# A change to a kernel

A Trainium2 kernel in raw Bass. Each change is traced through the code before it is run; then its result is given, and at the end why.

## The inputs

From the reference program:

~~~python
kernel_name = 'mk_vit_tower_d2_tok_img768_r4_1eecf5'
~~~

The reference program's inputs, by name, type and shape:

~~~text
x: float32 [64, 3, 96, 96]
L0_tok_g1: float32 [36, 768]
L0_tok_W: float32 [192, 768]
L0_tok_b: float32 [192]
L0_tok_g2: float32 [36, 192]
L0_attn_w_qkv: float32 [192, 576]
L0_attn_b_qkv: float32 [576]
L0_attn_scale: float32 [12]
L0_attn_w_proj: float32 [192, 192]
L0_attn_b_proj: float32 [192]
L0_ffn_Wqk: float32 [192, 384]
L0_ffn_bqk: float32 [384]
L0_ffn_Wv: float32 [3, 192, 64]
L0_ffn_bv: float32 [3, 64]
L0_ffn_conv_w: float32 [64, 1, 3]
L0_ffn_conv_b: float32 [64]
L0_ffn_glob: float32 [4, 64]
L0_ffn_pos_bias: float32 [64, 64]
L0_ffn_Wg1: float32 [192, 32]
L0_ffn_bg1: float32 [32]
L0_ffn_Wg2: float32 [32, 3]
L0_ffn_bg2: float32 [3]
L0_ffn_Wp: float32 [192, 192]
L0_ffn_bp: float32 [192]
L1_attn_Wq: float32 [192, 192]
L1_attn_bq: float32 [192]
L1_attn_Wk: float32 [192, 192]
L1_attn_bk: float32 [192]
L1_attn_Wv: float32 [192, 192]
L1_attn_bv: float32 [192]
L1_attn_rel_table: float32 [255, 192]
L1_attn_Wpk: float32 [192, 192]
L1_attn_bpk: float32 [192]
L1_attn_Wpq: float32 [192, 192]
L1_attn_bpq: float32 [192]
L1_attn_Wo: float32 [192, 192]
L1_attn_bo: float32 [192]
L1_ffn_gate_w: float32 [192, 4]
L1_ffn_gate_b: float32 [4]
L1_ffn_gate_center: float32 [4]
L1_ffn_w1: float32 [4, 192, 768]
L1_ffn_b1: float32 [4, 768]
L1_ffn_w2: float32 [4, 768, 192]
L1_ffn_b2: float32 [4, 192]
~~~

## The kernel

This version passes the check below. Parts that the changes do not touch are left out, as marked.

~~~python
from contextlib import ExitStack
import numpy as np
import concourse.bass as bass
from concourse import mybir
F32 = mybir.dt.float32
U32 = mybir.dt.uint32
BF16 = mybir.dt.bfloat16
ALU = mybir.AluOpType
ACT = mybir.ActivationFunctionType
AX = mybir.AxisListType.X
B, CH, IMG, PS = 64, 3, 96, 16
NTOK = (IMG // PS) ** 2
FEAT = CH * PS * PS
KF = FEAT // 128
C = 192
HC = C // 2
H, D = 12, 16
GI = 3
TT = GI * NTOK
NT = 2 * -(-B // (2 * GI))
BP = NT * GI
NP = NT // 2
# ... lines 23 to 47 left out
    ("before", TT), ("id_high", NT), ("id_low", NT), ("tile_at", NM), ("row_no", TM)]
# ... lines 49 to 57 left out
    at, out = 0, {}
# ... lines 59 to 66 left out
def build(nc, x_in, tok_in, w_in, moe_in, rel2, rel3, xn_rows, h_rows, out):
    ctx = ExitStack()
    with ctx:
        def sb(name, shape, dtype=F32):
            return ctx.enter_context(nc.sbuf_tensor(name, shape, dtype))
        names = """tok_first tok_consts w_first w_consts w_late side_tables moe_weights load_x0 load_x1 xg_ready ssq_ready tok_ps
# ... lines 73 to 77 left out
            row_max centred exped row_sum row_max1 centred1 exped1 row_sum1 pn_ready pt_ps pT_ready o_ps oT_ready y_ps
# ... lines 79 to 87 left out
        sem = {n: ctx.enter_context(nc.semaphore(n)) for n in names}
# ... lines 89 to 105 left out
        xnT_a = sb("xnT_a", [HC + 1, 2, 2, TT])
# ... lines 107 to 114 left out
        xnT_b = sb("xnT_b", [HC + 1, 2, 2, TT])
        xnT_c = sb("xnT_c", [HC + 1, 2, 2, TT])
# ... lines 117 to 122 left out
        oT = sb("oT", [HC + 1, 2, 2, TT])
# ... lines 124 to 198 left out
        tile_id = view(q_flat, sort_at, TT, NT * NM).bitcast(BF16)\
            .rearrange("p (t d m) -> p t d m", t=NT, d=2)
        cnt = view(q_flat, sort_at, TT, 2, NE * NT)
        place = view(q_flat, sort_at, TT, NE * NT)
        e_tiles = view(q_flat, sort_at, TT, NE)
        e_start = view(q_flat, sort_at, TT, NE)
        spot = view(q_flat, sort_at, TT, NT)
        spot_in = view(q_flat, sort_at, TT, NT)
        id_low = view(q_flat, sort_at, 128, NM)
        id_sum = view(q_flat, sort_at, 128, NM)
        id_hole = view(q_flat, sort_at, 128, NM)
        mx = view(k_flat, moe_at, 128, 2, C)
        mh = view(k_flat, moe_at, 128, 2, C)
        my = view(k_flat, moe_at, 128, 2, C)
        mxT = view(k_flat, moe_at, HC + 1, 2, 2, TM)
        w1_now = tail[0:HC + 1, 0:2 * 2 * HID].rearrange("p (u c n) -> p u c n", u=2, c=2)
        tail_at[0] = 2 * 2 * HID
        hidT = view(tail, tail_at, 128, 2, HID)
        ps = ctx.enter_context(nc.psum_tensor("ps", [128, 8, 512], F32))
        def bk(n):
            return ps[:, n, :]
        def bank(u, n):
            return ps[:, 4 * u + n, :]
        def c1(u, n, rows=TT):
            return col[0:rows, u, n:n + 1]
        wt = tokw("wt").rearrange("p (k n) -> p k n", k=KF)
        ident = tokw("ident")
        load_x = [sem["load_x0"], sem["load_x1"]]
        got_x, got_h, put = ([sem["%s%d" % (n, u)] for u in range(2)] for n in ("got_x", "got_h", "put"))
        KINDS = (0, 1, 2, 4)
        GATE, GATE_P = 17, 6
        stats, mean, rstd_in, rstd, xn_s, xnT_ps, xnT_s = (
            {k: sem["%s%d" % (n, k)] for k in KINDS}
            for n in ("stats", "mean", "rstd_in", "rstd", "xn", "xnT_ps", "xnT"))
        norm_at = {0: 16, 1: 64, 2: 64, 4: 64}
# ... lines 234 to 240 stand in the diff
        high_terms_at = rel_flat[NT * TT * 8 * NTOK:NT * TT * 12 * NTOK].rearrange("(m x) -> m x", x=4 * NTOK)
        saved = rel3.rearrange("(p t) r x -> p (t r x)", t=2)[:, 0:HC * 2 * 2 * TT].rearrange("p (q x) -> p q x", q=HC)
        v_at = HC * 2 * 2 * TT
        v_saved_at = rel3.rearrange("(p t) r x -> p (t r x)", t=2)[:, v_at:v_at + TT * 2 * C]\
            .rearrange("p (t c) -> p t c", t=TT)
        def tiles_of(i):
            return bass.ds(i * 2, 2)
        def pair_cols(n):
            return col[0:TT, :, n:n + 1]
        block = ctx.enter_context(nc.Block())
        def plain(eng):
            eng.nop(nofuse=True)
        @block.sync
        def _(sp):
            sp.dma_start(x_sb[:, 0, :], x_in[0]).then_inc(load_x[0], 16)
            sp.dma_start(tokc[:, 0:TOK_FIRST], tok_in[:, 0:TOK_FIRST]).then_inc(sem["tok_first"], 16)
            sp.dma_start(x_sb[:, 1, :], x_in[1]).then_inc(load_x[1], 16)
            sp.dma_start(tokc[:, TOK_FIRST:TOK_USED], tok_in[:, TOK_FIRST:TOK_USED]).then_inc(sem["tok_consts"], 16)
            at_mask, at_scale = W_AT["head_mask"][0], W_AT["head_scale"][0]
            for u in range(2):
                rows = slice(64 * u, 64 * u + 64)
                sp.dma_start(head_cols[rows, :], w_in[0:64, at_mask:at_mask + 6]).then_inc(sem["side_tables"], 16)
                sp.dma_start(scale_cols[rows, 1, :], w_in[32:96, at_scale:at_scale + 2])\
                    .then_inc(sem["side_tables"], 16)
            sp.dma_start(scale_cols[0:96, 0, :], w_in[0:96, at_scale:at_scale + 2]).then_inc(sem["side_tables"], 16)
            sp.dma_start(scale_cols[96:128, 0, :], w_in[0:32, at_scale:at_scale + 2])\
                .then_inc(sem["side_tables"], 16)
            def load_pixels(i, u):
                before = (i - 1) * 2 + u
                sp.wait_ge(sem["xg_ready"], before + 1)
                plain(sp)
                sp.wait_ge(sem["ssq_ready"], GI * (before + 1))
                plain(sp)
                sp.dma_start(x_sb[:, u, :], x_in[i * 2 + u]).then_inc(load_x[u], 16)
            def store_v(i, s):
# ... lines 276 to 286 left out
            def save_norm(i):
                sp.wait_ge(xnT_s[2], i + 1)
                plain(sp)
                sp.dma_start(saved[i], xnT_c[0:HC].rearrange("p u c t -> p (u c t)")).then_inc(sem["xnT_saved"], 16)
# ... lines 291 to 324 left out
            def load_norm(i, first=False):
# ... lines 326 to 328 left out
                sp.dma_start(xnT_a[0:HC].rearrange("p u c t -> p (u c t)"), saved[i]).then_inc(sem["load_xnT"], 16)
            def load_terms(i, first=False):
# ... lines 331 to 333 left out
                for n, (table, lo, hi) in enumerate(((low_terms_at, 0, 8 * NTOK), (high_terms_at, 8 * NTOK, 12 * NTOK))):
# ... lines 335 to 377 left out
        def _(pe):
            def project_tokens(dst, lhs, weights):
                for c in range(2):
                    rows = HC + c
# ... lines 382 to 384 left out
            def project_features(dst, weights, lo, n, rhs):
                for c in range(2):
                    rows = HC + c
# ... lines 388 to 390 left out
            def project_wide(dst, weights, lo, n, both):
                for c in range(2):
                    rows = HC + c
# ... lines 394 to 396 left out
            def project_halves(dst, weights, both):
                for c in range(2):
                    rows = HC + c
# ... lines 400 to 411 left out
            def embed(i, u, lo=0, hi=KF):
                t = i * 2 + u
                pe.wait_ge(sem["xg_ready"], t + 1)
                for k in range(lo, hi):
                    nc.tensor.matmul(bk(u)[0:TT, 0:C], xg[:, u, k * TT:(k + 1) * TT],
                                     wt[:, k, :], start=(k == 0), stop=(k == KF - 1))
                if hi < KF:
                    return
                pe.wait_ge(sem["ssq_ready"], GI * (t + 1))
                nc.tensor.matmul(bk(u)[0:TT, C:C + GI], tokw("pixel_mean"), ssq[:, u, :],
                                 start=True, stop=True).then_inc(sem["tok_ps"], 1)
            def embed_square(i):
                for u in range(2):
                    pe.wait_ge(sem["ysum_ready"], i * 2 + u + 1)
                    last = nc.tensor.matmul(bk(u)[0:TT, C:C + 1], tokw("same_image")[0:TT, :],
                                            c1(u, 2), start=True, stop=True)
                last.then_inc(sem["rms2_ps"], 1)
            def transpose_norm(k, i, n=None):
                pe.wait_ge(xn_s[k], i * 2 + 2)
                for u in range(2):
                    for c in range(2):
                        at = (2 * u + c) * TT
                        last = nc.tensor.transpose(bk(norm_bank[k] if n is None else n)[0:HC, at:at + TT],
                                                   norm_out[k][:, u, c * HC:(c + 1) * HC], ident[0:TT, 0:TT])
                last.then_inc(xnT_ps[k], 1)
            def front_v(weights, n, sides=(0, 1)):
                for u in sides:
                    last = project_tokens(bk(n)[0:TT, u * C:(u + 1) * C], xnT_a[:, u], weights)
                last.then_inc(sem["v_ps"], 1) if 1 in sides else None
            def scores(at):
                pe.wait_ge(sem["qz_ready"], at + 1)
                pe.wait_ge(sem["kblk_ready"], at + 1)
                for m in range(3):
                    for b in range(GI):
                        i0, j0 = b * TT, b * NTOK
                        for s in range(2):
                            rows = slice(64 * s, 64 * s + 64)
                            q, k = (qz2, kblk2) if m == 2 else (qz[:, m], kblk[:, m])
                            dst = bk(4 + s)[0:TT, m * 144:(m + 1) * 144].rearrange("p (h j) -> p h j", h=4)
                            last = nc.tensor.matmul(dst, q[rows, i0:i0 + TT], k[rows, :, j0:j0 + NTOK],
                                                    start=(b == 0), stop=(b == GI - 1))
                last.then_inc(sem["s_ps"], 1)
            def turn(at, banks):
                pe.wait_ge(sem["pn_ready"], at + 1)
                for n in range(12):
                    u, k = n // 6, n % 6
                    group = k // 2 * 6 + u * 2 + k % 2 if k < 4 else u * 6 + k
                    last = nc.tensor.transpose(bk(banks[n // 4])[0:SLOT, n % 4 * TT:(n % 4 + 1) * TT],
# ... lines 460 to 481 stand in the diff
                pe.wait_ge(xnT_s[1], i + 1)
                project_wide(bk(7)[0:GH, 0:2 * TT], slab("fg1"), 0, GH, xnT_b).then_inc(sem["f_g1_ps"], 1)
                for n, name in enumerate(("fq", "fk")):
                    project_halves(bk(2 + n)[:, 2 * TT:3 * TT], slab(name), xnT_b)
                if logits is not None:
                    ffn_logits(i, logits)
                project_wide(bk(2)[:, 0:2 * TT], slab("fq"), 0, 128, xnT_b).then_inc(sem["f_q_ps"], 1)
                project_wide(bk(3)[:, 0:2 * TT], slab("fk"), 0, 128, xnT_b).then_inc(sem["f_qk_ps"], 1)
            def ffn_gate_v(i, n=None):
                pe.wait_ge(sem["f_g1_ready"], i + 1)
                for u in range(2):
                    project_tokens(bk(7)[0:TT, u * C:(u + 1) * C], xnT_b[:, u], slab("fv"))
                    if u == 0 and n is not None:
                        embed_square(n)
                for u in range(2):
                    last = nc.tensor.matmul(bk(7)[0:TT, 2 * C + u * E0:2 * C + (u + 1) * E0], f_g1T[:, u, :],
                                            w("fg2")[0:GH + 1, :], start=True, stop=True)
                last.then_inc(sem["f_v_ps"], 1)
            def ffn_logits(i, n):
                pe.wait_ge(sem["f_g1_ready"], i + 1)
                for u in range(2):
                    last = nc.tensor.matmul(bk(n)[0:TT, 2 * C + u * E0:2 * C + (u + 1) * E0], f_g1T[:, u, :],
                                            w("fg2")[0:GH + 1, :], start=True, stop=True)
                last.then_inc(sem["f_l_ps"], 1)
            def ffn_v(i):
                for u in range(2):
                    last = project_tokens(bk(7)[0:TT, u * C:(u + 1) * C], xnT_b[:, u], slab("fv"))
                last.then_inc(sem["f_v_ps"], 1)
            def ffn_scores(i):
                pe.wait_ge(sem["f_copied"], i + 1)
                pe.wait_ge(sem["f_conv_ready"], i + 1)
                for m in range(3):
                    for e in range(2):
                        rows = slice(64 * e, 64 * e + 64)
                        q, k = (f_q2, f_k2) if m == 2 else (f_q[:, m], f_k[:, m])
# ... lines 517 to 520 left out
                pe.wait_ge(sem["f_pn"], i + 1)
                for n in range(2 * E0):
                    last = nc.tensor.transpose(bk(first_bank + n // E0)[0:TT, n % E0 * TT:(n % E0 + 1) * TT],
                                               pr[:, n * TT:(n + 1) * TT], ident[0:TT, 0:TT])
                last.then_inc(sem["f_pt_ps"], 1)
            def ffn_values(i):
                pe.wait_ge(sem["f_pT"], i + 1)
                for u in range(2):
                    for e in range(E0):
                        lo, at = HD0 * (e % 2), (2 * u + e // 2) * TT
                        block = 3 * u + 2 if e == 2 else 3 * e + u
                        last = nc.tensor.matmul(bk(6)[lo:lo + HD0, at:at + TT], f_v[:, u, e * HD0:(e + 1) * HD0],
                                                pT[:, block, :], start=True, stop=True)
                last.then_inc(sem["f_o_ps"], 1)
            def ffn_out(i):
                pe.wait_ge(sem["f_oT"], i + 1)
                for u in range(2):
                    nc.tensor.matmul(bk(6)[0:TT, u * C:(u + 1) * C], f_oT[:, u, 0, :], w("fpa"),
                                     start=True, stop=False)
                    last = nc.tensor.matmul(bk(6)[0:TT, u * C:(u + 1) * C], f_oT[0:HD0 + 1, u, 1, :],
                                            w("fpb")[0:HD0 + 1, :], start=False, stop=True)
                last.then_inc(sem["f_y_ps"], 1)
            def keep_clock(n, count):
                for _ in range(count):
                    nc.tensor.matmul(bk(n)[:, 0:432], ident, tokw("wt")[:, 0:432], start=True, stop=True)
            def step(n, a, b, c, first=False):
                if b is not None:
                    if c is not None:
                        pe.wait_ge(sem["f_copied"], c + 1)
                        pe.wait_ge(sem["f_v_copied"], c + 1)
                    else:
                        keep_clock(7, 2)
                    turn(b, TURN0)
                if c is not None:
                    if a is not None:
                        pe.wait_ge(sem["rms2_in"], a + 1)
# ... lines 557 to 563 stand in the diff
                        keep_clock(3, 1)
                if b is not None:
                    if c is not None and not first:
                        pe.wait_ge(sem["l1_q_stored"], c)
                    project_out(b, slab("o0"), 4)
                if a is not None:
                    pe.wait_ge(xnT_s[0], a + 1)
                    project_heads("q0", "k0", 6, 7, xnT_a, sem["q_ps"], sem["k_ps"])
                    front_v(slab("v0"), V0)
                if c is not None:
                    if b is not None:
                        pe.wait_ge(sem["h1"], b + 1)
                    if not first:
# ... lines 577 to 586 stand in the diff
                    embed(n, 0)
                if c is not None:
                    pe.wait_ge(sem["f_v_copied"], c + 1)
                    if a is not None:
                        pe.wait_ge(sem["qz_ready"], a + 1)
                    ffn_values(c)
                if b is not None:
                    if a is not None:
                        pe.wait_ge(sem["kblk_ready"], a + 1)
                    transpose_norm(1, b)
                if a is not None:
                    if b is not None and c is None:
                        pe.wait_ge(sem["h1"], b + 1)
                    scores(a)
                if c is not None:
                    ffn_out(c)
                if n is not None:
                    embed(n, 1)
                if a is not None and b is None:
                    keep_clock(7, 3)
                if b is not None:
                    if a is not None:
                        pe.wait_ge(sem["v_copied"], a + 1)
                    ffn_project(b)
                if c is not None and n is not None:
                    transpose_norm(2, c)
                if b is not None:
                    ffn_gate_v(b, n)
                if n is not None and b is None:
                    embed_square(n)
                if c is not None and n is not None:
                    pe.wait_ge(xnT_s[2], c + 1)
                    if a is not None:
                        pe.wait_ge(sem["biased"], a + 1)
                    project_heads("q1", "k1", 4, 5, xnT_c, sem["l1_q_ps"], sem["l1_k_ps"])
            def finish(b, c, d):
                pe.wait_ge(sem["f_copied"], c + 1)
                pe.wait_ge(sem["h2"], d + 1)
                pe.wait_ge(sem["biased"], b + 1)
# ... lines 626 to 632 stand in the diff
                pe.wait_ge(xnT_s[2], d + 1)
                project_heads("q1", "k1", 4, 5, xnT_c, sem["l1_q_ps"], sem["l1_k_ps"])
                keep_clock(3, 1)
                pe.wait_ge(sem["f_v_copied"], c + 1)
                transpose_norm(1, b)
                keep_clock(3, 1)
                pe.wait_ge(sem["f_biased"], 2 * c + 1)
                ffn_project(b, 1)
                pe.wait_ge(sem["l1_k_stored"], c)
                ffn_turn(c)
                pe.wait_ge(sem["f_logits"], b + 1)
                ffn_scores(b)
                ffn_values(c)
                ffn_v(b)
                ffn_out(c)
                for n, (name, table) in enumerate((("pk", "relrevT"), ("pq", "relT"))):
                    at = 2 * n * REL
                    project_features(bk(2)[0:128, at:at + REL], slab(name), 0, 128, slab(table))
                    for u in range(2):
                        last = project_features(bk(2)[64 * u:64 * u + 64, at + REL:at + 2 * REL], slab(name), 128, 64,
                                                slab(table))
                last.then_inc(sem["relT_ps"], 1)
                keep_clock(3, 2)
                ffn_turn(b, 0)
                keep_clock(3, 1)
                pe.wait_ge(sem["f_v_copied"], b + 1)
                transpose_norm(2, c, 7)
                pe.wait_ge(sem["h2"], c + 1)
                ffn_values(b)
                pe.wait_ge(xnT_s[2], c + 1)
                project_head("q1", 4, xnT_c, sem["l1_q_ps"])
                ffn_out(b)
                project_head("k1", 5, xnT_c, sem["l1_k_ps"])
                keep_clock(3, 2)
                transpose_norm(2, b)
                keep_clock(3, 1)
# ... lines 669 to 676 left out
            embed(0, 0)
            embed(0, 1)
# ... lines 679 to 732 left out
                    pe.wait_ge(sem["rel_high"], 6)
                pe.wait_ge(sem["rel_dve"], 6 + max(0, g - 1))
                low_terms(4 * ((g + 1) % 2), q_flat, pk_pairs, g)
            for g in range(6):
                pe.wait_ge(sem["rel_dve"], 6 + 5 + g)
                high_terms(4 * ((g + 1) % 2), qT_high, pk_pairs, g)
            pe.wait_ge(sem["rel_dve"], 18)
            def gate_product(c):
                pe.wait_ge(xnT_s[4], c + 1)
                for u in range(2):
                    last = project_tokens(bk(1)[0:TT, u * NE:(u + 1) * NE], xnT_b[:, u], slab("gate"))
                last.then_inc(sem["gate_ps"], 1)
            def step1(a, b, c, n=None, idle=0):
                if a is not None:
                    if b is not None:
                        pe.wait_ge(sem["biased2"], a)
                    scores(NP + a)
                    keep_clock(3, idle)
                if b is not None:
                    if a is None:
                        pe.wait_ge(sem["biased2"], NP)
                    elif c is not None:
                        pe.wait_ge(sem["choice_step"], c)
                    turn(NP + b, TURN1 if a is not None else TURN1_LAST)
                if n is not None:
                    pe.wait_ge(sem["load_xnT"], n * 16 + 16)
                    pe.wait_ge(sem["v_copied"], NP + n)
                    front_v(slab("v1"), V1, (0,))
                elif b is not None:
                    pe.wait_ge(sem["v_copied"], 2 * NP)
                    keep_clock(V1, 1)
                if c is not None:
                    pe.wait_ge(xnT_s[4], c)
                    if a is not None:
                        transpose_norm(4, c)
# ... lines 768 to 774 stand in the diff
                    if a is not None:
                        gate_product(c)
                    else:
                        if b is None:
                            keep_clock(V1, 3)
                        transpose_norm(4, c)
                    pe.wait_ge(sem["h3"], c + 1)
                if b is not None:
                    project_out(NP + b, slab("o1"), 7)
                if c is not None and a is None:
                    if b is None:
                        keep_clock(V1, 1)
                    pe.wait_ge(sem["choice_step"], c)
                    gate_product(c)
            step1(0, None, None)
            pe.wait_ge(sem["load_xnT"], 16)
            front_v(slab("v1"), V1)
            pe.wait_ge(sem["load_xnT"], 32)
            pe.wait_ge(sem["v_copied"], NP + 1)
            front_v(slab("v1"), V1)
            step1(1, 0, None, 2, 2)
            step1(2, 1, 0, 3)
            with pe.Fori(1, NP - 3) as i:
                step1(i + 2, i + 1, i, i + 3)
            step1(NP - 1, NP - 2, NP - 3)
            step1(None, NP - 1, NP - 2)
            step1(None, None, NP - 1)
            pe.wait_ge(sem["onehot"], 1)
            pe.wait_ge(sem["fills_ready"], 2)
            oh_all = oh.rearrange("p t e -> p (t e)")
            pe.wait_ge(sem["prefix_ready"], 4)
            nc.tensor.matmul(bk(2)[0:cells, 0:TT], oh_all, ones[0:TT, 0:TT], start=True, stop=True)\
                .then_inc(sem["count_ps"], 1)
            nc.tensor.matmul(bk(0)[0:TT, 0:cells], w("before")[0:TT, :], oh_all, start=True, stop=False)
            pe.wait_ge(sem["count_ready"], 1)
            nc.tensor.matmul(bk(0)[0:TT, 0:cells], count_rows, prefix[:, 0:cells], start=False, stop=True)
# ... lines 811 to 821 left out
            def turn_x(p, u):
                k = p * 2 + u
                pe.wait_ge(got_x[u], (p + 1) * 16)
                for c in range(2):
                    last = nc.tensor.transpose(bank(u, 2)[0:HC, c * TM:(c + 1) * TM],
                                               mx[:, u, c * HC:(c + 1) * HC], ident)
                last.then_inc(sem["x_turned_ps"], 1)
            def hidden(p, u):
# ... lines 830 to 832 left out
                for m in range(KH):
                    for c in range(2):
                        last = nc.tensor.matmul(bank(u, m // 3)[:, m % 3 * TM:(m % 3 + 1) * TM],
                                                w1_now[0:HC + c, u, c, m * 128:(m + 1) * 128],
                                                mxT[0:HC + c, u, c, :], start=(c == 0), stop=(c == 1))
# ... lines 838 to 877 left out
        def _(dve):
# ... lines 879 to 927 left out
            V.memset(xnT_a[HC:HC + 1], 1.0)
            V.memset(xnT_b[HC:HC + 1], 1.0)
            V.memset(xnT_c[HC:HC + 1], 1.0)
            V.memset(oT[HC:HC + 1], 1.0)
# ... lines 932 to 1097 left out
            def finish(b, c, d):
# ... lines 1099 to 1113 left out
                for n, pairs in enumerate((pk_pairs, pq_pairs)):
# ... lines 1115 to 1292 left out
            for d, digit in enumerate(("id_high", "id_low")):
# ... lines 1294 to 1313 left out
            V.memset(mxT[HC:HC + 1], 1.0).then_inc(sem["x_turned"], 1)
            def copy_x(p, u, first=False):
# ... lines 1316 to 1319 left out
                V.tensor_copy(mxT[0:HC, u], bank(u, 2)[0:HC, 0:2 * TM].rearrange("p (c t) -> p c t", c=2))\
                    .then_inc(sem["x_turned"], 1)
            def copy_weights(p, u, e, first=False):
# ... lines 1323 to 1325 left out
                V.tensor_copy(w1_now[:, u], w1[0:HC + 1, bass.ds(e, 1)].rearrange("p e c n -> p (e c) n"))\
# ... lines 1327 to 1361 left out
            add_bias(NP - 2, 1, e1)
            add_bias(NP - 1, 0, e2)
        @block.scalar
        def _(act):
            A = nc.scalar
            def copy_norm(k, i, n=None):
                act.wait_ge(xnT_ps[k], i + 1)
                A.activation(norm_outT[k][0:HC], bk(norm_bank[k] if n is None else n)[0:HC, 0:4 * TT]
                             .rearrange("p (u c t) -> p u c t", u=2, c=2), ACT.Copy).then_inc(xnT_s[k], 1)
            def copy_v(at, n, s, first=False):
                act.wait_ge(sem["v_ps"], at + 1)
                if not first:
                    act.wait_ge(sem["v_saved"], at * 16)
                A.activation(v_rows[s], bk(n)[0:TT, 0:2 * C], ACT.Copy).then_inc(sem["v_copied"], 1)
            def spread_v(at, s):
                act.wait_ge(sem["v_loaded"], 16 * (at + 1))
                for h in range(2):
                    cols = slice(16 * h, 16 * h + 16)
                    last = A.activation(vblk[64 * h:64 * h + NTOK, :, cols],
                                        v_sides[s].rearrange("p (g x) -> p g x", x=2 * D)[:, :, cols], ACT.Copy)
                last.then_inc(sem["vblk_ready"], 1)
            def diagonal(q):
                return q.rearrange("p u (b x) -> p u b x", b=GI)[:, :, :, 0:NTOK]
            q2_diagonal = qz2[:].rearrange("p (b x) -> p b x", b=GI)[:, :, 0:NTOK]
            def exponentials(at, scale):
                act.wait_ge(sem["centred"], at + 1)
                A.activation(pr_a[:], sc_a[:], ACT.Exp, scale=scale).then_inc(sem["exped"], 1)
            def exponentials1(i):
                for s in range(2):
                    part = slice(s * H * NTOK, (s + 1) * H * NTOK)
                    act.wait_ge(sem["centred1"], 2 * i + 1 + s)
                    A.activation(pr_a[:, part], sc_a[:, part], ACT.Exp, scale=1.0 / (3.0 * D) ** 0.5)\
                        .then_inc(sem["exped1"], 1)
            def copy_turned(at, n, banks):
                act.wait_ge(sem["pt_ps"], 3 * at + n + 1)
# ... lines 1397 to 1406 stand in the diff
                    src = x_sb[:, u, :].rearrange("p (k b n) -> p k b n", k=KF, b=GI)[:, :, b, :]
                    A.activation(squares[:, u, b, :].rearrange("p (k n) -> p k n", k=KF), src, ACT.Square,
                                 accum_out=ssq[:, u, b:b + 1]).then_inc(sem["ssq_ready"], 1)
            def square_embedded(i, u):
                act.wait_ge(sem["y_ready"], i * 2 + u + 1)
                A.activation(y_squares[:, u, :], y_sb[:, u, :], ACT.Square,
                             accum_out=c1(u, 2)).then_inc(sem["ysum_ready"], 1)
            def copy_q(i):
                act.wait_ge(sem["q_ps"], i + 1)
                A.activation(diagonal(qz[:]), bk(6)[:, 0:2 * TT].rearrange("p (u b n) -> p u b n", u=2, b=GI),
                             ACT.Copy)
                A.activation(q2_diagonal, bk(6)[:, 2 * TT:3 * TT].rearrange("p (b n) -> p b n", b=GI), ACT.Copy)\
                    .then_inc(sem["qz_ready"], 1)
            def ffn_copies(i):
                scale = 1.0 / HD0 ** 0.5
                act.wait_ge(sem["f_q_ps"], i + 1)
                A.activation(f_q0[:, :, 1:NTOK + 1], bk(2)[0:HD0, 0:2 * TT].rearrange("p (m n) -> p m n", n=NTOK),
                             ACT.Copy).then_inc(sem["f_q0_ready"], 1)
                A.activation(f_q[HD0:128], bk(2)[HD0:128, 0:2 * TT].rearrange("p (u t) -> p u t", u=2), ACT.Copy)
                A.activation(f_q2[:], bk(2)[:, 2 * TT:3 * TT], ACT.Copy)
                act.wait_ge(sem["f_qk_ps"], i + 1)
                A.activation(f_k[:], bk(3)[:, 0:2 * TT].rearrange("p (u t) -> p u t", u=2), ACT.Copy, scale=scale)
                A.activation(f_k2[:], bk(3)[:, 2 * TT:3 * TT], ACT.Copy, scale=scale).then_inc(sem["f_copied"], 1)
            def ffn_gate_v(i, after):
                act.wait_ge(sem["f_v_ps"], i + 1)
                if after is not None:
                    act.wait_ge(sem["f_w_ready"], after + 1)
                A.activation(gs[:, :, 0:E0], bk(7)[0:TT, 2 * C:2 * C + 2 * E0].rearrange("p (u e) -> p u e", u=2),
                             ACT.Copy).then_inc(sem["f_logits"], 1)
                A.activation(f_v[:], bk(7)[0:TT, 0:2 * C].rearrange("p (u c) -> p u c", u=2), ACT.Copy)\
                    .then_inc(sem["f_v_copied"], 1)
            def gate_exp(i):
                act.wait_ge(sem["gcentred"], i + 1)
                A.activation(gs[:, :, 16:16 + E0], gs[:, :, 8:8 + E0], ACT.Exp).then_inc(sem["gexp"], 1)
            def gate_exp2(i):
                act.wait_ge(sem["gate_step"], i * GATE + GATE_P)
                A.activation(gs[:, :, 32:32 + E0], gs[:, :, 24:24 + E0], ACT.Exp).then_inc(sem["gexp2"], 1)
            def ffn_exponentials(i):
                act.wait_ge(sem["f_centred"], i + 1)
                A.activation(pr[:], sc[:], ACT.Exp).then_inc(sem["f_exped"], 1)
            def ffn_copy_turned(i, n=4):
                act.wait_ge(sem["f_pt_ps"], i + 1)
                A.activation(pT[:].rearrange("p (s m) t -> p s m t", s=2),
                             ps[0:TT, n:n + 2, 0:E0 * TT].rearrange("p s (m t) -> p s m t", m=E0), ACT.Copy)\
                    .then_inc(sem["f_pT"], 1)
            def ffn_copy_values(i):
                act.wait_ge(sem["f_o_ps"], i + 1)
                values = bk(6)[:, 0:4 * TT].rearrange("p (u c t) -> p u c t", u=2, c=2)
                A.activation(f_oT[0:HD0], values[0:HD0], ACT.Copy)
                A.activation(f_oT[HD0:128, :, 0, :], values[HD0:128, :, 0, :], ACT.Copy).then_inc(sem["f_oT"], 1)
            keep_q = (qT_low, qT_high, 4, "l1_q_ps", "l1_q_stored")
            keep_k = (kT_low, kT_high, 5, "l1_k_ps", "l1_k_stored")
            def keep_qk(i, sides=(keep_q, keep_k)):
                for low, high, n, done, stored in sides:
                    act.wait_ge(sem[done], i + 1)
                    plain(act)
                    A.activation(low[:, :, bass.ds(i * TT, TT)],
                                 bk(n)[:, 0:2 * TT].rearrange("p (u t) -> p u t", u=2), ACT.Copy)
                    A.activation(high[:, bass.ds(i * TT, TT)], bk(n)[:, 2 * TT:3 * TT], ACT.Copy)\
                        .then_inc(sem[stored], 1)
            def step(n, a, b, c, first=False):
                if b is not None:
                    for m in range(3):
                        copy_turned(b, m, TURN0)
# ... lines 1471 to 1477 stand in the diff
                    ffn_exponentials(c)
                if n is not None:
                    square_pixels(n, 0)
                if a is not None:
                    copy_q(a)
                    copy_v(a, V0, 0, b is None)
                if c is not None:
                    ffn_copy_turned(c)
                if n is not None:
                    square_pixels(n, 1)
                if c is not None:
                    ffn_copy_values(c)
                if b is not None:
                    copy_norm(1, b)
                if n is not None:
                    square_embedded(n, 0)
                if a is not None:
                    exponentials(a, 1.0)
                    spread_v(a, 0)
                if n is not None:
                    square_embedded(n, 1)
                if b is not None:
                    ffn_copies(b)
                if n is None:
                    ffn_gate_v(b, c)
                    return
                if c is not None:
                    if not first:
                        act.wait_ge(sem["xnT_saved"], c * 16)
                    copy_norm(2, c)
                if b is not None:
                    ffn_gate_v(b, c)
                    gate_exp(b)
                if c is not None:
                    keep_qk(c)
            def ffn_gate(i, n):
                act.wait_ge(sem["f_l_ps"], 1)
                act.wait_ge(sem["f_w_ready"], i)
                A.activation(gs[:, :, 0:E0], bk(n)[0:TT, 2 * C:2 * C + 2 * E0].rearrange("p (u e) -> p u e", u=2),
                             ACT.Copy).then_inc(sem["f_logits"], 1)
            def ffn_copy_v(i):
                act.wait_ge(sem["f_v_ps"], i + 1)
                A.activation(f_v[:], bk(7)[0:TT, 0:2 * C].rearrange("p (u c) -> p u c", u=2), ACT.Copy)\
                    .then_inc(sem["f_v_copied"], 1)
            def finish(b, c, d):
# ... lines 1523 to 1529 stand in the diff
                ffn_exponentials(c)
                keep_qk(d)
                copy_norm(1, b)
                ffn_gate(b, 1)
                ffn_copies(b)
                gate_exp(b)
                ffn_copy_turned(c)
                gate_exp2(b)
                ffn_copy_values(c)
                ffn_copy_v(b)
                ffn_exponentials(b)
                ffn_copy_turned(b, 0)
                act.wait_ge(sem["xnT_saved"], c * 16)
                copy_norm(2, c, 7)
                ffn_copy_values(b)
                keep_qk(c)
                act.wait_ge(sem["xnT_saved"], b * 16)
                copy_norm(2, b)
                keep_qk(b, (keep_k, keep_q))
            early = W_AT[W_PACK[EARLY][0]][0]
            act.dma_start(wc[:, 0:GI], w_in[:, 0:GI]).then_inc(sem["w_first"], 16)
            act.wait_ge(sem["fills_ready"], 1)
            A.activation(y_squares[:, 0, 0:1], ones[0:TT, 0:1], ACT.Square)
            act.wait_ge(sem["tok_first"], 16)
            act.dma_start(wc[:, GI:early], w_in[:, GI:early]).then_inc(sem["w_consts"], 16)
            act.wait_ge(sem["ones_ready"], 1)
            step(0, None, None, None)
            act.wait_ge(load_x[1], 32)
            act.dma_start(wc[:, early:], w_in[:, early:]).then_inc(sem["w_late"], 16)
            act.wait_ge(sem["fills_ready"], 6)
            step(1, 0, None, None)
            step(2, 1, 0, None)
            step(3, 2, 1, 0, first=True)
            with act.Fori(1, NP - 3) as i:
                step(i + 3, i + 2, i + 1, i)
            step(None, NP - 1, NP - 2, NP - 3)
            finish(NP - 1, NP - 2, NP - 3)
            keys_low = rel_low.rearrange("p i r (h j) -> p r i h j", h=2)
            keys_high = rel_high.rearrange("p i q (h j) -> p q i h j", h=2)
            for g in range(6):
                act.wait_ge(sem["rel_ps"], g + 1)
                for r in range(2, 4):
                    last = A.activation(keys_low[:, r, :, :, g * GROUP:(g + 1) * GROUP],
                                        bk(4 * (g % 2) + r)[0:BP, 0:GROUP * 72].rearrange("p (j h i) -> p i h j", j=GROUP, h=2),
                                        ACT.Copy)
                last.then_inc(sem["rel_act"], 1)
            for g in range(6):
                n = 2 * (g % 2)
                act.wait_ge(sem["rel_ps"], 6 + g + 1)
                A.activation(keys_high[:, 0, :, :, g * GROUP:(g + 1) * GROUP],
                             bk(n)[0:97, 0:GROUP * 72].rearrange("p (j h i) -> p i h j", j=GROUP, h=2),
                             ACT.Copy).then_inc(sem["rel_act"], 1)
            def spread_q1(i):
                act.wait_ge(sem["s_ps"], NP + i)
                plain(act)
                part = bass.ds(i * TT, TT)
                A.activation(diagonal(qz[:]), qT_low[:, :, part].rearrange("p u (b n) -> p u b n", b=GI), ACT.Copy)
                plain(act)
                A.activation(q2_diagonal, qT_high[:, part].rearrange("p (b n) -> p b n", b=GI), ACT.Copy)\
                    .then_inc(sem["qz_ready"], 1)
            def step1(n, a, b, c):
                if b is not None:
                    for m in range(3):
                        copy_turned(NP + b, m, TURN1 if a is not None else TURN1_LAST)
                if n is not None:
                    spread_q1(n)
# ... lines 1596 to 1602 stand in the diff
                    copy_norm(4, c)
                if n is not None:
                    copy_v(NP + n, V1, 1)
                if a is not None:
                    spread_v(NP + a, 1)
            spread_q1(0)
            copy_v(NP, V1, 1)
            step1(1, 0, None, None)
            step1(2, 1, 0, None)
            step1(3, 2, 1, 0)
            with act.Fori(1, NP - 3) as i:
                step1(i + 3, i + 2, i + 1, i)
            step1(None, NP - 1, NP - 2, NP - 3)
            step1(None, None, NP - 1, NP - 2)
            step1(None, None, None, NP - 1)
            def activate(p, u, first=False):
                k = p * 2 + u
                if not first:
                    act.wait_ge(sem["moe_ps"], k - 1)
                for half in range(2):
                    act.wait_ge(sem["hid_ps"], 2 * k + 1 + half)
                    A.activation(hidT[:, u, half * 3 * TM:(half + 1) * 3 * TM], bank(u, half)[:, 0:3 * TM],
                                 ACT.Gelu).then_inc(sem["hid_ready"], 1)
            activate(0, 0, True)
            activate(0, 1, True)
            with act.Fori(1, NP - 1) as i:
                for u in range(2):
                    activate(i, u)
            activate(NP - 1, 0)
        @block.gpsimd
        def _(pool):
            G = nc.gpsimd
            def power(k, i):
                c0 = norm_at[k]
                pool.wait_ge(mean[k], i * 2 + 2)
                plain(pool)
# ... lines 1639 to 1825 left out
def _put(pack, at, name, a, rows=0):
# ... lines 1827 to 1830 left out
def _slab(weights, bias):
    n = weights.shape[1]
    out = np.zeros((HC + 1, 2, n), np.float32)
    out[0:HC] = weights.reshape(2, HC, n).transpose(1, 0, 2)
    out[HC, 1] = bias
    return out
def layout(a):
# ... lines 1838 to 1879 left out
    _put(wp, W_AT, "head_mask", (np.arange(HC)[:, None] // D == head).astype(np.float32))
    _put(wp, W_AT, "head_scale", np.repeat(a["L0_attn_scale"], D).reshape(2, HC).T)
# ... lines 1882 to 1896 left out
    moe[:HC + 1, :2 * NE * HID] = np.stack([_slab(w1, b1) for w1, b1 in zip(a["L1_ffn_w1"], a["L1_ffn_b1"])],
                                           1).reshape(HC + 1, -1)
# ... lines 1899 to 1914 left out
~~~

## The check

Each version is built for the chip and then run in the instruction-level simulator with its race detector on. The run must end, and the outputs must be finite and agree with the reference within bounds. A version can fail by a data race, a semaphore race, a deadlock, NaN or inf, wrong values, a read of memory that it has not written, or a refusal by the build. The simulator fills memory that was never written with NaN and refuses most reads of bytes that still belong to an earlier tile.

## Change 1, to the kernel above

~~~diff
--- before.py
+++ after.py
@@ -234,7 +234,7 @@
         norm_out = {0: xn_a, 1: xn_b, 2: xn_b, 4: xn_b}
         norm_outT = {0: xnT_a, 1: xnT_b, 2: xnT_c, 4: xnT_b}
         norm_bank = {0: 2, 1: 7, 2: 6, 4: 3}
-        V0, V1 = 2, 2
+        V0, V1, O0, O_LAST, O1 = 2, 2, (3, 2), (3, 5), (0, 6)
         TURN0, TURN_LAST, TURN1, TURN1_LAST = (6, 7, 2), (6, 5, 2), (0, 1, 6), (0, 4, 6)
         rel_flat = rel2.rearrange("t p x -> (t p x)")
         low_terms_at = rel_flat[0:NT * TT * 8 * NTOK].rearrange("(m x) -> m x", x=8 * NTOK)
@@ -460,22 +460,22 @@
                                                pp[:, group * 128:group * 128 + SLOT], ident[0:TT, 0:TT])
                     if n % 4 == 3:
                         last.then_inc(sem["pt_ps"], 1)
-            def values(at, n):
-                for u in range(2):
+            def values(at, banks):
+                for u, n in enumerate(banks):
                     pe.wait_ge(sem["pT_ready"], 3 * at + 2 + u)
                     for b in range(GI):
                         for c in range(2):
                             for r in range(3):
                                 p = 3 * c + r
-                                i0 = (2 * u + c) * TT + b * NTOK
+                                i0 = c * TT + b * NTOK
                                 last = nc.tensor.matmul(bk(n)[32 * r:32 * r + 32, i0:i0 + NTOK],
                                                         vblk[0:SLOT, (b * 2 + u) * 6 + p, :],
                                                         pTa[:, 6 * u + p, b * NTOK:(b + 1) * NTOK],
                                                         start=True, stop=True)
-                last.then_inc(sem["o_ps"], 1)
+                    last.then_inc(sem["o_ps"], 1)
             def project_out(at, weights, n):
-                pe.wait_ge(sem["oT_ready"], at + 1)
-                for u in range(2):
+                for u in range(2):
+                    pe.wait_ge(sem["oT_ready"], 2 * at + u + 1)
                     last = project_tokens(bk(n)[0:TT, u * C:(u + 1) * C], oT[:, u], weights)
                 last.then_inc(sem["y_ps"], 1)
             def ffn_project(i, logits=None):
@@ -557,7 +557,7 @@
                     ffn_scores(c)
                 if b is not None:
                     pe.wait_ge(sem["vblk_ready"], b + 1)
-                    values(b, 3)
+                    values(b, O0)
                 if a is not None:
                     transpose_norm(0, a)
                     if b is None:
@@ -577,10 +577,10 @@
                         pe.wait_ge(sem["l1_k_stored"], c)
                     if n is not None:
                         pe.wait_ge(sem["f_biased"], 2 * c + 1)
-                        embed(n, 0, 0, 2)
+                        embed(n, 0, 0, 4)
                     ffn_turn(c)
                     if n is not None:
-                        embed(n, 0, 2)
+                        embed(n, 0, 4)
                 elif n is not None:
                     if a is not None:
                         pe.wait_ge(sem["rms2_in"], a + 1)
@@ -626,7 +626,7 @@
                 turn(b, TURN_LAST)
                 ffn_scores(c)
                 pe.wait_ge(sem["vblk_ready"], b + 1)
-                values(b, 3)
+                values(b, O_LAST)
                 transpose_norm(2, d)
                 project_out(b, slab("o0"), 2)
                 pe.wait_ge(sem["biased"], b + 1)
@@ -768,7 +768,7 @@
                 if b is not None:
                     pe.wait_ge(sem["vblk_ready"], NP + b + 1)
                     pe.wait_ge(sem["pT_ready"], 3 * (NP + b) + 3)
-                    values(NP + b, 0)
+                    values(NP + b, O1)
                 if n is not None:
                     front_v(slab("v1"), V1, (1,))
                 if c is not None:
@@ -1397,10 +1397,11 @@
                 A.activation(pTa[:, 4 * n:4 * n + 4, :],
                              bk(banks[n])[0:SLOT, 0:4 * TT].rearrange("p (k t) -> p k t", k=4), ACT.Copy)\
                     .then_inc(sem["pT_ready"], 1)
-            def copy_values(at, n):
-                act.wait_ge(sem["o_ps"], at + 1)
-                A.activation(oT[0:HC], bk(n)[0:HC, 0:4 * TT].rearrange("p (u c t) -> p u c t", u=2, c=2), ACT.Copy)\
-                    .then_inc(sem["oT_ready"], 1)
+            def copy_values(at, banks):
+                for u, n in enumerate(banks):
+                    act.wait_ge(sem["o_ps"], 2 * at + u + 1)
+                    A.activation(oT[0:HC, u], bk(n)[0:HC, 0:2 * TT].rearrange("p (c t) -> p c t", c=2), ACT.Copy)\
+                        .then_inc(sem["oT_ready"], 1)
             def square_pixels(i, u):
                 act.wait_ge(load_x[u], (i + 1) * 16)
                 for b in range(GI):
@@ -1471,7 +1472,7 @@
                 if c is not None:
                     gate_exp2(c)
                 if b is not None:
-                    copy_values(b, 3)
+                    copy_values(b, O0)
                 if a is not None:
                     copy_norm(0, a)
                 if c is not None:
@@ -1523,7 +1524,7 @@
                 for m in range(3):
                     copy_turned(b, m, TURN_LAST)
                 gate_exp(c)
-                copy_values(b, 3)
+                copy_values(b, O_LAST)
                 act.wait_ge(sem["xnT_saved"], d * 16)
                 copy_norm(2, d)
                 gate_exp2(c)
@@ -1596,7 +1597,7 @@
                 if c is not None and a is not None:
                     copy_norm(4, c)
                 if b is not None:
-                    copy_values(NP + b, 0)
+                    copy_values(NP + b, O1)
                 if a is not None:
                     exponentials1(a)
                 elif c is not None:
~~~

### Trace

1. The diff, hunk by hunk.
- Constants: O0=(3,2), O_LAST=(3,5), O1=(0,6) are added.
- `values`: side u writes bank `banks[u]`, columns c*TT+b*NTOK (0..215). `o_ps` rises twice per tile.
- `project_out`: waits `oT_ready` 2*at+u+1 before each side.
- PE `step`: `values(b, O0)`. The embed split moves from 2 to 4.
- PE `finish`: `values(b, O_LAST)`. PE `step1`: `values(NP+b, O1)`.
- ACT `copy_values`: two activations per tile, each waiting `o_ps` 2*at+u+1 and incrementing `oT_ready`.
- ACT `step`, `finish`, `step1`: the matching bank pairs.

2. Sizes and counts. NTOK=36, TT=108, B=64, GI=3, so NT=2*11=22 and NP=11. Tile 0: `o_ps` goes to 1 after side 0 and 2 after side 1; ACT waits 1 and 2. `oT_ready` goes 1, 2; PE waits 1 and 2. Middle tile at=5: waits 11 and 12 against increments 11 and 12. Last tile at=NP+10=21: 43 and 44. Across layers, NP tiles give 22, and tile 11 starts at 23. Printed producers and consumers agree. Other waits on these two names could stand in omitted lines; none is guessed.

3. Shapes. The source `bk(n)[0:HC, 0:2 * TT]` is 96 rows by 216 columns, viewed [96,2,108]; the destination `oT[0:HC, u]` is [96,2,108]. They match. PSUM fp32 is read by ScalarE into SBUF, which is legal. Output rows 32*r for r=0..2 cover 96 rows, and (c,b) cover all 216 columns. Row 96 of oT still comes from its memset.

4. Does side 0 read pTa too early? It waits `pT_ready` 3*at+2, so groups 0..7 are copied; side 0 reads 6*0+p = 0..5. Side 1 waits 3*at+3 and reads 6..11. Both are covered.

5. Is bank 2 free when side 1 of O0 writes it? TURN0=(6,7,2) puts turned group 2 there. ACT's third `copy_turned` reads it, and its increment makes `pT_ready` 3b+3, which side 1 waits for. The write is ordered after that read.

6. Who writes bank 2 after `values(b, O0)`? The PE lines are:
`values(b, O0)`
`if a is not None:` / `transpose_norm(0, a)`.
With `norm_bank = {0: 2, ...}`, `transpose_norm(0, a)` writes bank 2, rows 0:96, columns 0..431. That covers all of side 1's result. Its only wait is `pe.wait_ge(xn_s[0], a*2+2)`. The former values bank was 3, so this neighbour was harmless before.

7. Who reads side 1's result? ACT `copy_values(b, O0)` with u=1 waits `o_ps` 2b+2 and reads `bk(2)[0:HC, 0:216]`. Its increment takes `oT_ready` to 2b+2. PE waits for that in `project_out(b, slab("o0"), 4)`, which stands after `transpose_norm(0, a)`. That wait cannot protect the read.

8. Could `xn_s[0]` carry the order indirectly? Its producer lines are omitted. On ACT, `copy_values(b, O0)` is directly followed by `copy_norm(0, a)`, which itself waits `xnT_ps[0]` from this transpose. Any ACT increment from there on comes too late, for it would close a cycle. The only signal that shows the side 1 read finished in time is `oT_ready` reaching 2b+2. No DVE or Pool hunk changes a wait on it, and a wait written for the old count of one per tile, at+1, would not reach 2b+2 for any b. PE also cannot get it through `y_ps`, since `project_out` is issued later. So nothing plausible supplies the order.

9. First trip by hand: `step(2, 1, 0, None)`, b=0, a=1. PE issues side 0 in bank 3 (`o_ps`=1) and side 1 in bank 2 (`o_ps`=2), waits `xn_s[0]` >= 4, then transposes into bank 2. ACT may be copying side 0, with side 1 unread. The two engines meet in bank 2, quadrants 0..2. The Trainium skill's PSUM page says a TensorE write and a ScalarE read of one bank and quadrant at once raise a collision, and the hardware does not arbitrate. If the write lands first, oT takes transposed xn instead of attention values.
Middle trip i=5: b=6, a=7, side 1 makes `o_ps`=14, `xn_s[0]` >= 16; the same gap. Last with a: `step(3+7...)` in the loop, i=7, b=8, a=9, the same. `step(None, 10, 9, 8)` has both a and b, too.

10. Is bank 3 sound for side 0? It holds the FFN key projection until `f_copied` c+1, which PE waits for before `turn` when c is present. With c absent, no FFN tile is pending there. Closed by that wait.

11. Embed split: k=0..3 then 4..5, KF=6. `start` falls on k=0 and `stop` on k=5, in bank 0. The interposed `ffn_turn(c)` has its default banks omitted, but ACT reads `ps[0:TT, 4:6]` for it, so bank 0 is not touched and the group stays whole.

12. `finish`: side 1 in bank 5 follows TURN_LAST=(6,5,2), whose copy of bank 5 is covered by `pT_ready`. `transpose_norm(2, d)` goes to bank 6 and `project_out` to bank 2, clear of banks 3 and 5. The banks of `ffn_scores(c)` are omitted, so that point stays open.

13. `step1`: banks 0 and 6. `pT_ready` 3*(NP+b)+3 is waited beforehand, so both turned banks are read. `front_v` uses bank 2, `transpose_norm(4)` bank 3, `gate_product` bank 1. `project_out` waits `oT_ready` 2*at+2 before the next `turn` on PE reuses banks 0 and 6. Sound.

14. Weighing: counts, shapes and the second layer hold. The fault is the unordered PE write of bank 2 by `transpose_norm(0, a)` against the ACT read of side 1, met first in `step(2, 1, 0, None)`. No cycle arises from it. With the race detector on, a data race is expected to be reported before any value is compared.

Verdict before the run: it fails with a data race (chance of passing: 5 in 100).

### Result

The version failed with a data race.

~~~text
PsumBankConflict: PSUM bank conflict (core 0): PE WRITE(ps) and the earlier Activation READ(ps) both use PSUM bank 2, partitions 0-31, and nothing orders them: the earlier instruction is Activation instruction #32 and engine PE is only synchronized with Activation instructions through #30.
Prior Instruction I-4686 : ACT Activation wait:S[o_ps]>=2 out=[dt.float32@oT_set+216:[[432, 96], [1, 216]]] in=[dt.float32@ps_set+1024:[[4096, 96], [1, 216]], 0, 1, 0] func=ActivationFunctionType.Copy  update:S[oT_ready]++1
Current Instruction I-569 :  PE Matmult wait:S[xn0]>=4 out=[dt.float32@ps_set+1024:[[4096, 96], [1, 108]]] in=[dt.float32@tokc_set+1860:[[2096, 108], [1, 108]], dt.float32@xn_a_set:[[384, 108], [1, 96]]] start_tensor_calc=True stop_tensor_calc=True is_transpose=True tile_size=(128, 128) tile_position=(0, 0) 
~~~

## Trying a fix

Steps 6 to 9 found this: PE I-569, waiting only xn0>=4, writes bank 2; Activation I-4686 (instruction #32, PE synchronized through #30) reads side 1 there. The repair must move side 1 away from `transpose_norm(0, a)`; bank 7 keeps both halves overlapping, whereas an earlier `oT_ready` wait would hold PE.

~~~diff
--- before.py
+++ after.py
@@ -235,5 +235,5 @@
         norm_outT = {0: xnT_a, 1: xnT_b, 2: xnT_c, 4: xnT_b}
         norm_bank = {0: 2, 1: 7, 2: 6, 4: 3}
-        V0, V1, O0, O_LAST, O1 = 2, 2, (3, 2), (3, 5), (0, 6)
+        V0, V1, O0, O_LAST, O1 = 2, 2, (3, 7), (3, 5), (0, 6)
         TURN0, TURN_LAST, TURN1, TURN1_LAST = (6, 7, 2), (6, 5, 2), (0, 1, 6), (0, 4, 6)
         rel_flat = rel2.rearrange("t p x -> (t p x)")
~~~

TURN0 puts turned group 1 in bank 7; its copy raises `pT_ready` to 3b+2, and side 1 waits 3b+3. `project_out` waits for `oT_ready` 2b+2 before `project_heads` or `transpose_norm(1, b)` reuses bank 7. No count changes and no wait is added, so no new cycle arises. The remaining risk is a left-out wait still using an old count, or left-out `ffn_scores` banks, which likely avoid the turned ones. Chance of passing: 88 in 100.

The patched version passed the check.

The run confirms that side 1 in bank 7 passes; the patched version was not run on a chip. The patch cures the fault and adds no wait. Both halves and the two `oT_ready` increments stay, and only the second bank of `O0` changes. That `ffn_scores` likely avoids the turned banks is a guess at left-out lines. The try says that the repair must move side 1, which is too strict: a wait for `oT_ready` 2*b+2 before `transpose_norm(0, a)` would also order the write after the copy, though it was not run. The embed split was not tested alone.

## Why change 1 failed

The rule is the one in the message: two engines' accesses to one PSUM bank and the same group of 32 partitions must be ordered, whichever columns they touch. Before the change `values(b, 3)` wrote all of the result to bank 3, so `transpose_norm(0, a)` in bank 2 needed no order against its copy.

A chip would be harmed when the two overlap: the Trainium skill's PSUM page says that a TensorE write and a ScalarE read of one bank and quadrant raise `PSUM_COLLISION`, unarbitrated, and that colliding reads mostly return wrong data.

The trace in hindsight. The forecast before the first run was right. Steps 6, 7 and 9 decided it, and they hold. Step 8 rested partly on the left-out producer of `xn_s[0]`; for the reported trip the message settles that doubt, since the copy of side 1 lies beyond the last Activation instruction PE is synchronized with. Step 12 left the banks of `ffn_scores(c)` open, and the failing run did not settle them. The patched version keeps the split counts, `O_LAST`, `O1` and the embed split and passes the check, which agrees with steps 2, 11, 12 and 13. No second fault showed.

To carry over. When a change moves half of a PSUM result to another bank, find the accesses to that bank that other engines make before and after, and check that each pair is ordered. Here that is the next PE write: PE must have waited for the ACT copy of that half before it, not merely before the matmul that uses the copied data.
